# A change to a kernel

A Trainium2 kernel in raw Bass. Each change is traced through the code before it is run; then its result is given, and at the end why.

## The inputs

From the reference program:

~~~python
kernel_name = 'mk_audio_tower_d1_tok_audfeat1024_r4_69e794'
~~~

The reference program's inputs, by name, type and shape:

~~~text
x: float32 [32, 750, 256]
L0_tok_h0: float32 [8]
L0_attn_Wk: float32 [256, 256]
L0_attn_Wr: float32 [256, 256]
L0_attn_Wo: float32 [256, 256]
L0_attn_time_decay: float32 [256]
L0_attn_time_first: float32 [256]
L0_ffn_router_w: float32 [256, 8]
L0_ffn_router_b: float32 [8]
L0_ffn_W1: float32 [8, 256, 1024]
L0_ffn_b1: float32 [8, 1024]
L0_ffn_W2: float32 [8, 1024, 256]
L0_ffn_b2: float32 [8, 256]
~~~

## The kernel

This version passes the check below. Parts that the changes do not touch are left out, as marked.

~~~python
from contextlib import ExitStack
import concourse.bass as bass
from concourse import mybir
ALU = mybir.AluOpType
ACT = mybir.ActivationFunctionType
F32 = mybir.dt.float32
F32R = mybir.dt.float32r
BF16 = mybir.dt.bfloat16
I32 = mybir.dt.int32
U32 = mybir.dt.uint32
AX = mybir.AxisListType
P = 128
B, T_IN, C = 32, 750, 256
# ... lines 14 to 19 left out
HC = C // P
SEQ = 2 * HC
TP = T + 1
REST = T - P
# ... lines 24 to 32 left out
PAIR_TOK = 2 * T
E, FF = 8, 1024
# ... lines 35 to 44 left out
ROW = C + 3
# ... lines 46 to 50 left out
WROW = 2 * FF + FC * C + FC
PIECE = (2 * FF + FC * C) // FC
W2AT, B1AT = 2 * FF, 2 * FF + FC * C
# ... lines 54 to 61 left out
SETUP = BAND1 + BAND2 + (K_FIRST * P + K_REST * REST) + R * C + LIST // P // FILL * LW + 3 * C
# ... lines 63 to 65 left out
class Pair:
    def __init__(self, q):
        self.q, self.s = q, q % 2
    def at(self, per_pair, more=0):
        return self.q * per_pair + more
    def slot_at(self, per_use, more=0):
        return self.q // 2 * per_use + more
# ... lines 73 to 77 left out
class Tables:
    def __init__(self, nc, ctx):
# ... lines 80 to 86 left out
        self.ident = sb("ident", [P, P])
        self.h = sb("h", [P, 3 * PAIRS, C])
# ... lines 89 to 92 left out
        with nc.sbuf_tensor("frames", [P, 4 * NKI * C], F32) as self.frames, nc.sbuf_tensor("setup", [P, SETUP], F32) as self.setup:
# ... lines 94 to 96 left out
        assert B1AT + 2 * HC * TS == 4 * NKI * C and B1AT <= SETUP
# ... lines 98 to 104 left out
        def sem(name):
            return ctx.enter_context(nc.semaphore(name))
        self.idx_ready = sem("idx_ready")
        self.listed = [sem("listed0"), sem("listed1")]
        self.rows_stored = [sem(f"rows_stored{s}") for s in range(XS)]
        self.placing, self.choice = sem("placing"), sem("choice")
        self.xt_done, self.xhi_done, self.xlo_done = sem("xt_done"), sem("xhi_done"), sem("xlo_done")
        self.whi_done, self.wlo_done = sem("whi_done"), sem("wlo_done")
        self.w_in, self.tid_in, self.x_in = ([sem(f"{n}{s}") for s in range(2)] for n in ("w_in", "tid_in", "x_in"))
# ... lines 114 to 137 left out
def rounds(body, drain):
    def pairs(i):
        return [Pair(i - lag) if 0 <= i - lag < PAIRS else None for lag in range(STEPS)]
# ... lines 141 to 144 left out
def tokens_to_experts(nc, x, taps, taps_down, wkT, wrT, woT, decay, first, rw, rb, ew, out, rows, lists, tables):
# ... lines 146 to 150 left out
    def sem(name):
        return ctx.enter_context(nc.semaphore(name))
    with ctx:
        wk, wr, wo = sb("wk", [P, HC, C]), sb("wr", [P, HC, C]), sb("wo", [P, HC, C])
# ... lines 155 to 160 left out
        for n in (BAND1, BAND2, K_FIRST * P, K_REST * REST, R * C, LIST // P // FILL * LW, 3 * C):
# ... lines 162 to 164 left out
        nobody, xn = nobody.bitcast(U32), xn.rearrange("p (t c) -> p t c", c=C)
        ident = tables.ident
        before, ones = sb("before", [P, P], BF16), sb("ones", [P, P], BF16)
# ... lines 168 to 174 left out
        st1, st2 = sb("st1", [P, 3, 6]), sb("st2", [P, 3, 6])
        mv1, mv2 = sb("mv1", [P, 3, 2]), sb("mv2", [P, 3, 2])
        lv1, rs1, nb1 = (sb(n, [P, 3]) for n in ("lv1", "rs1", "nb1"))
        lv2, rs2, nb2 = (sb(n, [P, 3]) for n in ("lv2", "rs2", "nb2"))
# ... lines 179 to 191 left out
        oT = sb("oT", [P, HC, PAIR_TOK])
        h1 = sb("h1", [P, 2, 3, C])
# ... lines 194 to 196 left out
            sb(n, [P, 3, E]) for n in ("lg", "eq", "cand", "oh1", "lg2", "cand2", "oh2", "place", "pl1", "pl2"))
        sel = sb("sel", [P, 3, E], BF16)
        m1, m2, i1, i2, dm, ed, ed1 = (sb(n, [P, 3]) for n in ("m1", "m2", "i1", "i2", "dm", "ed", "ed1"))
        slots = tables.slots
        reach_i, nth_i = sb("reach_i", [P, E, DEEP], I32), sb("nth_i", [P, AHEAD], I32)
        whole, behind = sb("whole", [P, E, DEEP]), sb("behind", [P, AHEAD, E, DEEP])
        at, group = sb("at", [P, AHEAD]), sb("group", [P, AHEAD])
        reg = sb("reg", [P, E])
        ej, part, found = tables.ej, tables.part, tables.found
        conv_ps, wo_ps, kr_ps = ps("conv_ps", 2), ps("wo_ps", 2), [ps("kr_ps0"), ps("kr_ps1")]
        tp_ps, cnt_ps = ps("tp_ps"), ps("cnt_ps")
        x2_ps = tp_ps[:, 0:3 * P], wo_ps[:, 512:512 + 3 * P]
        lg_ps = cnt_ps[:, 0:24].rearrange("p (t e) -> p t e", e=E)
        rank_ps, tot_ps = cnt_ps[:, 32:56], cnt_ps[:, 64:72]
        params, loaded = sem("params"), sem("loaded")
        iotas, consts, bands, filt_done, ready = sem("iotas"), sem("consts"), sem("bands"), sem("filt_done"), sem("ready")
        setup_act, pads = sem("setup_act"), sem("pads")
        seeded = sem("seeded")
        x_loaded = [sem("x_loaded0"), sem("x_loaded1")]
        h1_stored = [sem("h1_stored0"), sem("h1_stored1")]
# ... lines 217 to 223 stand in the diff
        diffs, clamped, exps, state = sem("diffs"), sem("clamped"), sem("exps"), sem("state")
        inv_ready, o_ready, wo_done = sem("inv_ready"), sem("o_ready"), sem("wo_done")
        xn2_ready, t2T_done, t2T_taken = sem("xn2_ready"), sem("t2T_done"), sem("t2T_taken")
        lg_done, gate_exp, rank_done = sem("lg_done"), sem("gate_exp"), sem("rank_done")
        choice, placing = tables.choice, tables.placing
        early = sem("early")
        xt_done, xhi_done, xlo_done = tables.xt_done, tables.xhi_done, tables.xlo_done
# ... lines 231 to 237 stand in the diff
        @block.sync
        def _(sp):
            for dst, src, step in ((band1, taps, 2), (band2, taps_down, 1)):
                sp.dma_start(dst[0:KM, :], bass.AP(src.tensor, src.offset, [[step, KM], [1, dst.shape[1]]])).then_inc(bands, 16)
            sp.dma_start(dec[:, :], decay).then_inc(params, 16)
            sp.dma_start(u[:, :], first).then_inc(params, 16)
            def load(q):
                if q.q >= 2:
                    sp.wait_ge(conv_done, q.at(1, -1))
                for b in range(2):
                    for lo, n in ((0, K_FIRST), (K_FIRST, K_REST)):
                        src = x[q.at(2, b), STARTS[lo]:STARTS[lo] + n * P, :].rearrange("(s p) c -> p s c", p=P)
                        sp.dma_start(xin[:, q.s, b, lo:lo + n], src).then_inc(x_loaded[q.s], 16)
            load(Pair(0))
            for dst, src in ((wk, wkT), (wr, wrT), (wo, woT), (rws, rw)):
                sp.dma_start(dst[:, :, :], src.rearrange("(k p) n -> p k n", p=P)).then_inc(loaded, 16)
            sp.dma_start(rbs[:, :], rb.rearrange("(a k) -> a k", a=1).partition_broadcast(P)).then_inc(loaded, 16)
            load(Pair(1))
            sp.wait_ge(pads, 2)
            for f in range(FILL):
                sp.dma_start(lists.rearrange("(f p n) a -> f p (n a)", p=P, f=FILL)[f], nobody[:, :]).then_inc(zeroed, 16)
            sp.dma_start(rows[NTOK:NTOK + 1, :], zrow[0:1, 0:ROW]).then_inc(zeroed, 16)
            sp.dma_start(out[NTOK:NTOK + TS, :].rearrange("(p r) c -> p (r c)", p=P),
                         zrow[:, :]).then_inc(zeroed, 16)
# ... lines 262 to 268 stand in the diff
                sp.wait_ge(placing, q.at(N_PLACE, 7))
                put(q, rows, xs[:, q.q % XS], rows_stored[q.q % XS])
            def body(p0, p1, p2, p3, p4):
                if p0.q + 2 < PAIRS:
                    load(Pair(p0.q + 2))
                if p2:
                    put_h1(p2)
                if p4:
                    put_rows(p4)
            def drain(p1, p2, p3, p4):
                if p4:
                    put_rows(p4)
                if p2:
                    put_h1(p2)
            rounds(body, drain)
            sp.wait_ge(zeroed, 16 * (FILL + 2))
            for s in range(2):
                sp.wait_ge(h1_stored[s], 16 * (PAIRS // 2))
        @block.gpsimd
        def _(pool):
            pool.iota(diag[:, :], [[1, P]], base=0, channel_multiplier=-1).then_inc(iotas, 1)
            pool.iota(eid_i[:, :], [[1, E]], base=0, channel_multiplier=0).then_inc(iotas, 1)
            pool.iota(reg_i[:, :], [[REG, E]], base=0, channel_multiplier=0).then_inc(iotas, 1)
            pool.iota(tok_i[:, :, :], [[PAIR_TOK, PAIRS], [P, 3]], base=0, channel_multiplier=1).then_inc(iotas, 1)
            pool.iota(tables.jcol_i[:, 0:NB], [[1, NB]], base=-AHEAD, channel_multiplier=0).then_inc(iotas, 1)
            pool.iota(tables.jcol_i[:, NB:NC], [[1, NC - NB]], base=0, channel_multiplier=0).then_inc(iotas, 1)
            pool.iota(tables.lim_i[:, :], [[TS, MAXT]], base=TS, channel_multiplier=0).then_inc(iotas, 1)
            pool.iota(tables.part_i[:, 0:R], [[1, R]], base=0, channel_multiplier=R).then_inc(iotas, 1)
            pool.iota(tables.part_i[:, R:R + 1], [[0, 1]], base=0, channel_multiplier=1).then_inc(iotas, 1)
            pool.iota(reach_i[:, :, :], [[REG, E], [TS, DEEP]], base=TS, channel_multiplier=0).then_inc(iotas, 1)
            pool.iota(nth_i[:, :], [[1, AHEAD]], base=0, channel_multiplier=0).then_inc(iotas, 1)
            pool.memset(zrow[:, :], 0.0).then_inc(pads, 1)
            pool.memset(nobody[:, :], NTOK).then_inc(pads, 1)
            pool.memset(c_eps[:, :], EPS).then_inc(pads, 1)
            pool.memset(es[:, 0, :, 0:1], 0.0).then_inc(pads, 1)
            pool.memset(es[:, 1, :, 0:1], 1.0).then_inc(pads, 1)
            pool.memset(c_one[:, :, :], 1.0).then_inc(pads, 1)
            pool.memset(c_before[:, :, :], BEFORE).then_inc(pads, 1)
            pool.wait_ge(pads, 7)
            def seeds(q):
                pool.wait_ge(kr_taken, q.at(4, 2))
                pool.tensor_tensor(kpad[:, q.s, :, 0:1], kpad[:, q.s, :, 1:2], c_before[:, :, :], ALU.add).then_inc(seeded, 1)
                pool.wait_ge(kr_taken, q.at(4, 4))
# ... lines 312 to 318 stand in the diff
                    pool.wait_ge(listed[s], 96 * len(range(s, KNOWN, 2)))
                fetch.tokens(t0)
                fetch.tokens(t1)
                h_read(2 * R * ROW + WROW)
                fetch.weights(t0)
            def first_rows(j, blocks):
                for s in range(XS):
                    pool.wait_ge(rows_stored[s], 16 * len(range(s, KNOWN, XS)))
                pool.wait_ge(tables.tid_in[j.s], 16)
                h_read(2 * R * ROW)
                fetch.rows(j, blocks, KNOWN * PAIR_TOK)
            def second_weights():
                h_read(2 * (R * ROW + WROW))
                fetch.weights(t1)
            def body(p0, p1, p2, p3, p4):
                if p1:
                    seeds(p1)
                if p4 and p4.q == KNOWN:
                    first_lists()
                if p4 and p4.q == KNOWN + 1:
                    first_rows(t0, range(0, 3))
                if p4 and p4.q == KNOWN + 2:
                    first_rows(t0, range(3, R))
                    first_rows(t1, range(0, 2))
                if p4 and p4.q == KNOWN + 3:
                    first_rows(t1, range(2, R))
                if p4:
                    fetch.scatter(p4)
            def drain(p1, p2, p3, p4):
                if p1:
                    seeds(p1)
                    second_weights()
                if p4.q < PAIRS - 1:
                    fetch.scatter(p4)
            pool.wait_ge(zeroed, 16 * (FILL + 2))
            pool.wait_ge(consts, 7)
            rounds(body, drain)
        @block.scalar
        def _(act):
            act.preload_act_table_set("natural_log_exp_and_others")
            act.wait_ge(params, 32)
            act.activation(nw[:, :], dec[:, :], ACT.Exp).then_inc(setup_act, 1)
            act.wait_ge(consts, 8)
            def hidden_in(q):
# ... lines 363 to 368 stand in the diff
                act.wait_ge(kr_done, q.at(4, j + 1))
                act.activation(dst, kr_ps[k][:, 0:PAIR_TOK].rearrange("p (b t) -> p b t", b=2), ACT.Copy).then_inc(kr_taken, 1)
            def root(q, stats, n, at, var, lv, rs, done):
                act.wait_ge(stats, q.at(n, at))
                act.activation(lv[:, :], var, ACT.Ln, bias=c_eps[:, 0:1]).then_inc(done, 1)
                act.wait_ge(done, q.at(2, 1))
                act.activation(rs[:, :], lv[:, :], ACT.Exp, scale=-0.5).then_inc(done, 1)
# ... lines 376 to 382 stand in the diff
                for t in range(3):
                    act.activation(xn[:, t, :], tile_of_h(q, t), ACT.Identity,
# ... lines 385 to 390 stand in the diff
                                   bias=nb2[:, t:t + 1], scale=rs2[:, t:t + 1]).then_inc(xn2_ready, 1)
            def xnT_in(q):
                act.wait_ge(kr_done, q.at(4))
                for k in range(HC):
                    act.wait_ge(t1_done, q.at(HC, k + 1))
                    act.activation(xnT[:, k, :], kr_ps[k][:, 0:PAIR_TOK], ACT.Copy).then_inc(t1_taken, 1)
            def x2T_in(q):
                act.wait_ge(lg_done, q.at(1))
                for k in range(HC):
                    act.wait_ge(t2T_done, q.at(HC, k + 1))
                    act.activation(x2T[:, k, :], x2_ps[k], ACT.Copy).then_inc(t2T_taken, 1)
            def gate(q):
                act.wait_ge(choice, q.at(N_CHOICE, 10))
                act.wait_ge(placing, q.at(N_PLACE))
                act.activation(ed[:, :], dm[:, :], ACT.Exp).then_inc(gate_exp, 1)
            def sigmoid_exp(q):
                act.wait_ge(kr_taken, q.at(4, 4))
                act.wait_ge(state, q.at(N_STATE))
                act.activation(er[:, :, :], v[:, q.s, :, 1:TP], ACT.Exp, scale=-1.0).then_inc(er_ready, 1)
            def decays(q):
                act.wait_ge(diffs, q.at(N_DIFF, 2))
# ... lines 412 to 416 left out
                act.wait_ge(state, q.at(N_STATE))
# ... lines 418 to 422 left out
            def log_sigmoid(q):
                act.wait_ge(state, q.at(N_STATE, 1))
                act.activation(lner[:, :, :], er[:, :, :], ACT.Ln).then_inc(inv_ready, 1)
            def log_divisor(q):
                act.wait_ge(state, q.at(N_STATE, 3))
                act.activation(lnd[:, :, :], den[:, :, :], ACT.Ln).then_inc(inv_ready, 1)
            def inverse(q):
                act.wait_ge(state, q.at(N_STATE, 5))
                act.wait_ge(o_ready, q.at(1))
                act.activation(inv[:, :, :], lsum[:, :, :], ACT.Exp, scale=-1.0).then_inc(inv_ready, 1)
            def first_weights(pieces):
                act.wait_ge(tables.w_in[0], 16)
                act.wait_ge(conv_done, PAIRS)
                for k in pieces:
                    act.activation(tables.whi0[:, k * PIECE:(k + 1) * PIECE], tables.raw[:, 0, k * PIECE:(k + 1) * PIECE], ACT.Copy).then_inc(whi_done, 1)
            def first_rows():
                for k in range(HC):
                    act.wait_ge(xt_done, k + 1)
                    act.activation(tables.xhi0[:, k, :], xt[k], ACT.Copy).then_inc(xhi_done, 1)
            def body(p0, p1, p2, p3, p4):
                hidden_in(p0)
                if p4:
                    gate(p4)
                if p1:
                    kr(p1, 0)
                if p3:
                    norm_2(p3)
                if p1:
                    kr(p1, 1)
                if p2:
                    inverse(p2)
                if p3:
                    x2T_in(p3)
                root_1(p0)
                if p1:
                    kr(p1, 2)
                    kr(p1, 3)
                norm_1(p0)
                if p1:
                    sigmoid_exp(p1)
                    decays(p1)
# ... lines 464 to 469 stand in the diff
                    root_2(p2)
            def drain(p1, p2, p3, p4):
                if p4:
                    gate(p4)
                if p1:
                    kr(p1, 0)
                if p3:
                    norm_2(p3)
                if p1:
                    kr(p1, 1)
                if p2:
                    inverse(p2)
                if p3:
                    x2T_in(p3)
                if p1:
                    kr(p1, 2)
                    kr(p1, 3)
                    sigmoid_exp(p1)
                    decays(p1)
# ... lines 489 to 494 stand in the diff
                    first_rows()
                if p2:
                    root_2(p2)
            rounds(body, drain)
        @block.tensor
        def _(pe):
            pe.wait_ge(bands, 32)
            mats = []
            for s, start in enumerate(STARTS):
                o, n = (0, P) if s < K_FIRST else (P, REST)
                dst = conv_ps[:, s * P:(s + 1) * P] if s < K_FIRST else conv_ps[:, 512 + (s - K_FIRST) * REST:512 + (s - K_FIRST + 1) * REST]
                for q in range(NKM):
                    a = P + start - 2 * KM * q + LEFT
                    if 0 < a < BAND1 - P:
                        b = 2 * KM + 2 * o - KM * q
                        mats.append((dst, band1[0:KM, a:a + P], band2[0:KM, b:b + 2 * n:2], s))
            for i, (dst, lhs, rhs, s) in enumerate(mats):
                last = pe.matmul(dst, lhs, rhs, start=i == 0 or mats[i - 1][3] != s, stop=i == len(mats) - 1 or mats[i + 1][3] != s)
            last.then_inc(filt_done, 1)
            pe.wait_ge(ready, 2)
            pe.wait_ge(consts, 4)
            def transposes(src, dst, done, k):
                for t in range(3):
                    last = pe.transpose(dst[:, t * P:(t + 1) * P], src[:, t, k * P:(k + 1) * P], ident[:, :])
                last.then_inc(done, 1)
            def parts(b):
                low, high = ([(filt[:, s, o:o + REST], s) for s in HALVES[o // REST]] for o in (0, REST))
                return low, high, [(filt_rest[:, s, :], K_FIRST + s) for s in range(K_REST)]
            def conv(q):
                pe.wait_ge(x_loaded[q.s], q.slot_at(64, 64))
                pe.wait_ge(h_taken, q.at(1))
                thirds = [(b, part) for b in range(2) for part in parts(b)]
                for t in range(3):
                    for n in range(HALF_N):
                        for half, (b, part) in enumerate(thirds[2 * t:2 * t + 2]):
                            if n < len(part):
                                weights, block = part[n]
                                last = pe.matmul(conv_ps[half * REST:(half + 1) * REST, t * C:(t + 1) * C], weights, xin[:, q.s, b, block, :],
                                                 start=n == 0, stop=n == len(part) - 1)
# ... lines 534 to 545 stand in the diff
                pe.wait_ge(kr_taken, q.at(4, max(0, j - 1)))
                m = j % 2
                for k in range(HC):
                    last = pe.matmul(kr_ps[m][:, 0:PAIR_TOK], (wk, wr)[j // 2][:, k, m * P:(m + 1) * P], xnT[:, k, :],
                                     start=k == 0, stop=k == HC - 1)
                last.then_inc(kr_done, 1)
            def ranks(q):
                pe.wait_ge(placing, q.at(N_PLACE))
                pe.wait_ge(choice, q.at(N_CHOICE, N_CHOICE))
                flat = sel[:, :, :].rearrange("p t e -> p (t e)")
                pe.matmul(rank_ps[:, 2 * E:3 * E], ones[:, :], flat[:, 0:E], start=True, stop=False, skip_group_check=True)
                pe.matmul(rank_ps[:, E:3 * E], ones[:, :], flat[:, 0:2 * E], start=False, stop=False, skip_group_check=True)
                pe.matmul(rank_ps, before[:, :], flat, start=False, stop=True, skip_group_check=True)
                for t in range(3):
                    last = pe.matmul(tot_ps, ones[:, :], sel[:, t, :], start=t == 0, stop=t == 2)
                last.then_inc(rank_done, 1)
            def transpose_1(q):
                pe.wait_ge(xn_ready, q.at(3, 3))
                pe.wait_ge(kr_taken, q.at(4))
                for k in range(HC):
                    transposes(xn, kr_ps[k], t1_done, k)
            def transpose_2(q):
                pe.wait_ge(xn2_ready, q.at(3, 3))
                pe.wait_ge(t2T_taken, q.at(HC))
                for k in range(HC):
                    transposes(xs[:, q.q % XS], x2_ps[k], t2T_done, k)
            def first_rows():
                pe.wait_ge(h_taken, PAIRS)
                pe.wait_ge(tables.x_in[0], 16 * R)
                for k in range(HC):
                    for r in range(R):
                        last = pe.transpose(xt[k][:, r * P:(r + 1) * P], tables.xg[:, 0, r, k * P:(k + 1) * P], ident[:, :])
                    last.then_inc(xt_done, 1)
            def logits(q):
                pe.wait_ge(t2T_taken, q.at(HC, HC))
                if q.q:
                    pe.wait_ge(placing, q.at(N_PLACE, 2 - N_PLACE))
                for t in range(3):
                    for k in range(HC):
                        last = pe.matmul(cnt_ps[:, t * E:(t + 1) * E], x2T[:, k, t * P:(t + 1) * P], rws[:, k, :],
                                         start=k == 0, stop=k == HC - 1)
                last.then_inc(lg_done, 1)
            def body(p0, p1, p2, p3, p4):
                conv(p0)
                if p1:
                    if p1.q == 0:
                        pe.wait_ge(loaded, 16 * 5)
                    kr(p1, 0)
                if p4:
                    ranks(p4)
                if p1:
                    kr(p1, 1)
                    kr(p1, 2)
                if p3:
                    transpose_2(p3)
                if p1:
                    kr(p1, 3)
# ... lines 603 to 608 stand in the diff
                if p1:
                    kr(p1, 0)
                if p4:
                    ranks(p4)
                if p1:
                    kr(p1, 1)
                    kr(p1, 2)
                if p3:
                    transpose_2(p3)
                if p1:
                    kr(p1, 3)
# ... lines 620 to 625 stand in the diff
            rounds(body, drain)
        @block.vector
        def _(dve):
            dve.wait_ge(iotas, 4)
            dve.tensor_scalar(ident[:, :], diag[:, :], 0.0, None, ALU.is_equal).then_inc(consts, 1)
            dve.tensor_scalar(before[:, :], diag[:, :], 0.0, None, ALU.is_gt).then_inc(consts, 1)
            dve.memset(ones[:, :], 1.0).then_inc(consts, 1)
            dve.memset(wseq[:, :, :], 0.0).then_inc(consts, 1)
            dve.tensor_copy(eid[:, :], eid_i[:, :]).then_inc(consts, 1)
            dve.tensor_copy(ends[:, :], reg_i[:, :]).then_inc(consts, 1)
            dve.tensor_copy(tid[:, :, :, :], tok_i[:, :, :].unsqueeze(3).to_broadcast([P, PAIRS, 3, LW])).then_inc(consts, 1)
            dve.wait_ge(params, 32)
            dve.wait_ge(setup_act, 1)
            dve.tensor_scalar(w[:, :], nw[:, :], -1.0, None, ALU.mult).then_inc(consts, 1)
            dve.wait_ge(filt_done, 1)
            dve.tensor_copy(filt[:, :, :], conv_ps[:, 0:K_FIRST * P].rearrange("p (s t) -> p s t", t=P)).then_inc(ready, 1)
            rest = conv_ps[:, 512:512 + K_REST * REST].rearrange("p (s t) -> p s t", t=REST)
            dve.tensor_copy(filt_rest[:, :, :], rest).then_inc(ready, 1)
            dve.wait_ge(consts, 8)
            for k in range(HC):
                dve.tensor_scalar(wseq[:, 2 * k:2 * k + 2, :], wseq[:, 2 * k:2 * k + 2, :], w[:, k:k + 1], None, ALU.add).then_inc(consts, 1)
# ... lines 647 to 654 left out
            dve.wait_ge(consts, 16)
            dve.wait_ge(pads, 7)
            dve.wait_ge(loaded, 16 * 5)
            def flat(a):
                return a.rearrange("p a t -> p (a t)")
            def over_e(a):
                return a.unsqueeze(2).to_broadcast([P, 3, E])
            def over_t(a):
                return a.unsqueeze(1).to_broadcast([P, 3, E])
            def chosen(q, k):
                dve.wait_ge(choice, q.at(N_CHOICE, k))
            def placed(q, k):
                dve.wait_ge(placing, q.at(N_PLACE, k))
            def statistic_1(q, t):
                if t == 0:
                    dve.wait_ge(h_taken, q.at(1, 1))
                    dve.wait_ge(ln1, q.at(N_LN1))
                dve.bn_stats(st1[:, t, :], tile_of_h(q, t)).then_inc(ln1, 1)
            def mean_1(q, t):
                dve.wait_ge(ln1, q.at(N_LN1, t + 1))
# ... lines 675 to 684 stand in the diff
                dve.wait_ge(used, q.at(3))
                dve.scalar_tensor_tensor(out=nb[:, :], in0=mv[:, :, 0], scalar=-1.0, in1=rs[:, :], op0=ALU.mult, op1=ALU.mult).then_inc(done, 1)
            def shift_1(q):
                shift(q, mv1, rs1, nb1, rstd1, xn_ready, ln1)
            def shift_2(q):
                shift(q, mv2, rs2, nb2, rstd2, xn2_ready, ln2)
            def running_max(q):
                dve.wait_ge(kr_taken, q.at(4, 2))
                dve.wait_ge(seeded, q.at(2, 1))
                dve.wait_ge(diffs, q.at(N_DIFF))
                dve.tensor_tensor_scan(flat(pp[:, :, :]), flat(wseq[:, :, :]), flat(kpad[:, q.s]), NEG, ALU.add, ALU.max).then_inc(diffs, 1)
            def difference(q):
                dve.wait_ge(clamped, q.at(4))
                dve.wait_ge(exps, q.at(N_EXP))
                dve.wait_ge(diffs, q.at(N_DIFF, 1))
                dve.tensor_tensor(dl[:, :, :], kpad[:, q.s, :, 1:TP], pp[:, :, 0:T], ALU.subtract).then_inc(diffs, 1)
            def sigmoid_divisor(q):
                dve.wait_ge(er_ready, q.at(1, 1))
                dve.tensor_scalar(flat(er[:, :, :]), flat(er[:, :, :]), EMAX, 1.0, ALU.min, ALU.add).then_inc(state, 1)
            def weights_sum(q):
                dve.wait_ge(exps, q.at(N_EXP, 1))
                dve.tensor_tensor_scan(flat(sb_[:, :, :]), flat(e1s), flat(e2s), 0.0, ALU.mult, ALU.add).then_inc(state, 1)
            def divisor(q):
                dve.wait_ge(inv_ready, q.at(N_INV))
                dve.wait_ge(exps, q.at(N_EXP, N_EXP))
                dve.wait_ge(state, q.at(N_STATE, 2))
                dve.scalar_tensor_tensor(out=den[:, :, :], in0=ey[:, :, :], scalar=CAP, in1=sb_[:, :, 0:T],
                                         op0=ALU.min, op1=ALU.add).then_inc(state, 1)
            def value_now(q):
                dve.wait_ge(kr_taken, q.at(4, 4))
                dve.wait_ge(exps, q.at(N_EXP, N_EXP))
                dve.wait_ge(state, q.at(N_STATE))
                dve.scalar_tensor_tensor(out=t2[:, :, :], in0=ey[:, :, :], scalar=CAP, in1=v[:, q.s, :, 1:TP],
                                         op0=ALU.min, op1=ALU.mult).then_inc(state, 1)
            def log_sum(q):
                dve.wait_ge(inv_ready, q.at(N_INV, 2))
                dve.tensor_tensor(flat(lsum[:, :, :]), flat(lnd[:, :, :]), flat(lner[:, :, :]), ALU.add).then_inc(state, 1)
            def weighted(q):
                dve.wait_ge(exps, q.at(N_EXP, 1))
                dve.wait_ge(seeded, q.at(2, 2))
                dve.wait_ge(state, q.at(N_STATE))
                dve.tensor_tensor(flat(e2sv[:, :, :]), flat(e2s), flat(v[:, q.s]), ALU.mult).then_inc(state, 1)
            def weighted_sum(q):
                dve.wait_ge(state, q.at(N_STATE, 6))
                dve.tensor_tensor_scan(flat(sa[:, :, :]), flat(e1s), flat(e2sv[:, :, :]), 0.0, ALU.mult, ALU.add).then_inc(state, 1)
            def numerator(q):
                dve.wait_ge(state, q.at(N_STATE, 7))
                dve.wait_ge(o_ready, q.at(1))
                dve.tensor_tensor(num[:, :, :], t2[:, :, :], sa[:, :, 0:T], ALU.add).then_inc(state, 1)
            def output(q):
                dve.wait_ge(state, q.at(N_STATE, N_STATE))
# ... lines 736 to 746 stand in the diff
                dve.tensor_tensor(lg[:, :, :], lg_ps, over_t(rbs[:, :]), ALU.add).then_inc(choice, 1)
            def best(q):
                chosen(q, 1)
                dve.tensor_reduce(m1[:, :], lg[:, :, :], AX.X, ALU.max).then_inc(choice, 1)
            def is_best(q):
                chosen(q, 2)
                dve.tensor_tensor(eq[:, :, :], lg[:, :, :], over_e(m1[:, :]), ALU.is_equal).then_inc(choice, 1)
            def best_numbers(q):
                chosen(q, 3)
                dve.scalar_tensor_tensor(out=cand[:, :, :], in0=eq[:, :, :], scalar=-float(E), in1=over_t(eid[:, :]),
                                         op0=ALU.mult, op1=ALU.add).then_inc(choice, 1)
            def first_number(q):
                chosen(q, 4)
                dve.tensor_reduce(i1[:, :], cand[:, :, :], AX.X, ALU.min).then_inc(choice, 1)
            def is_first(q):
                chosen(q, 5)
                if q.q:
                    placed(q, 5 - N_PLACE)
                dve.tensor_tensor(oh1[:, :, :], cand[:, :, :], over_e(i1[:, :]), ALU.is_equal).then_inc(choice, 1)
            def other_logits(q):
# ... lines 767 to 777 left out
            def first_expert(q):
                dve.wait_ge(rows_stored[q.q % XS], q.q // XS * 16)
                dve.tensor_scalar(xs[:, q.q % XS, :, C + 2], i1[:, :], float(E), None, ALU.add).then_inc(choice, 1)
# ... lines 781 to 802 left out
            def whole_tiles():
                placed(Pair(KNOWN - 1), 2)
# ... lines 805 to 862 left out
            def first_gate(q):
                placed(q, 4)
                dve.reciprocal(xs[:, q.q % XS, :, C], ed1[:, :]).then_inc(placing, 1)
            def second_gate(q):
                placed(q, 6)
                dve.tensor_tensor(xs[:, q.q % XS, :, C + 1], ed[:, :], xs[:, q.q % XS, :, C], ALU.mult).then_inc(placing, 1)
# ... lines 869 to 876 left out
            def body(p0, p1, p2, p3, p4):
# ... lines 878 to 910 left out
                if p1:
                    running_max(p1)
                if p4 and p4.q == KNOWN - 1:
                    first_list_rows()
                    first_numbers()
                if p4:
                    second_places(p4)
                if p3:
                    lg_in(p3)
                if p1:
                    difference(p1)
                if p3:
                    best(p3)
                if p4:
                    gate_sum(p4)
                    first_places(p4)
                if p3:
                    is_best(p3)
                if p4:
                    first_gate(p4)
                if p1:
# ... lines 932 to 939 stand in the diff
                    first_number(p3)
                if p2:
                    statistic_2(p2, 0)
                if p3:
                    is_first(p3)
                if p2:
                    statistic_2(p2, 1)
                if p3:
                    other_logits(p3)
                if p2:
                    statistic_2(p2, 2)
                if p4:
                    first_slots(p4)
                if p3:
                    second(p3)
                if p4:
                    second_slots(p4)
                if p2:
                    mean_2(p2, 0)
                if p3:
# ... lines 960 to 982 left out
            def drain(p1, p2, p3, p4):
# ... lines 984 to 1015 left out
                    region()
                    first_weights(range(2, 3))
                if p3 and not p2:
                    first_weights(range(6, FC))
                    first_rows()
                if p3:
                    lg_in(p3)
                    best(p3)
                    is_best(p3)
                    best_numbers(p3)
                    first_number(p3)
                    is_first(p3)
                    other_logits(p3)
                    second(p3)
                    is_second_best(p3)
                    margin(p3)
                    first_expert(p3)
                    second_numbers(p3)
                    second_number(p3)
                    is_second(p3)
                    selected(p3)
# ... lines 1037 to 1043 stand in the diff
                        mean_2(p2, t)
                if p1:
                    weights_sum(p1)
                    divisor(p1)
                    value_now(p1)
                    log_sum(p1)
            rounds(body, drain)
class Tile:
    def __init__(self, n):
        self.n, self.s, self.i = n, n % 2, (n + 1) % 4
        self.r = SIZES[n] if self.exists() else R
        self.col = {R: 0, RH: NB}[self.r] + SIZES[:max(n, 0)].count(self.r)
    def number(self):
        return self.n
    def first(self):
        return self.n == 0
    def last(self):
        return self.n == NT - 1
    def nxt(self):
        return Tile(self.n + 1)
    def prev(self):
# ... lines 1065 to 1079 left out
    def at(self, per, more=0):
        return self.n * per + more
# ... lines 1082 to 1090 left out
def experts(nc, ew, b2, out, rows, lists, tables):
# ... lines 1092 to 1096 left out
    def sem(name):
        return ctx.enter_context(nc.semaphore(name))
    with ctx:
# ... lines 1100 to 1102 left out
        b1, b2s = sb("b1", [P, 2, FC]), sb("b2s", [P, 2, C])
# ... lines 1104 to 1107 left out
        ysum, yout = sb("ysum", [P, 2, R, C]), sb("yout", [P, 2, R, C])
# ... lines 1109 to 1113 left out
        idx_ready, w_in, tid_in, x_in, waits_over = tables.idx_ready, tables.w_in, tables.tid_in, tables.x_in, sem("waits_over")
        b2_in, y_sent = ([sem(f"{n}{s}") for s in range(2)] for n in ("b2_in", "y_sent"))
        xt_done, xhi_done, xlo_done = tables.xt_done, tables.xhi_done, tables.xlo_done
        whi_done, wlo_done, b1_done = tables.whi_done, tables.wlo_done, sem("b1_done")
        tab = sem("tab")
        hp_done, hid_done, hhi_done, hlo_done = sem("hp_done"), sem("hid_done"), sem("hhi_done"), sem("hlo_done")
        acc_done, y_taken, y_ready, marks = sem("acc_done"), sem("y_taken"), sem("y_ready"), sem("marks")
        N_MARK = 6
        ident, ends, region, onesE = tables.ident, tables.ends, tables.region, tables.ones[:, 0:E]
# ... lines 1123 to 1136 left out
        def acc_of(j, r):
            bank, half = (r, 0) if j.last() else (r // 2, r % 2)
            return acc[j.s][bank][:, half * C:(half + 1) * C]
        block = ctx.enter_context(nc.Block(no_gpsimd_drain=True))
        @block.gpsimd
        def _(pool):
# ... lines 1143 to 1151 left out
            def first():
                fetch.scatter(Pair(PAIRS - 1))
# ... lines 1154 to 1206 left out
        def _(act):
            def x_high(j, k):
                act.wait_ge(xt_done, j.at(HC, k + 1))
                act.activation(xhi[j.s][:, k, 0:j.r * P], xt[k][:, 0:j.r * P], ACT.Copy).then_inc(xhi_done, 1)
            def w_high(j, k):
# ... lines 1212 to 1214 left out
                act.activation(whi[j.s][:, a], raw[:, j.s, a], ACT.Copy).then_inc(whi_done, 1)
            def gated(j):
                act.wait_ge(marks, j.at(N_MARK, N_MARK))
                act.wait_ge(y_sent[j.s], j.rows_in_slot())
                for r in range(j.r):
                    act.wait_ge(y_taken, j.rows(r + 1))
                    act.activation(yout[:, j.s, r, :], ysum[:, j.s, r, :], ACT.Copy, scale=gate[:, j.i, r:r + 1]).then_inc(y_ready, 1)
# ... lines 1222 to 1248 left out
        def _(pe):
            def transposes(j):
                pe.wait_ge(x_in[j.s], j.rows_in_slot(j.r))
                pe.wait_ge(xlo_done, j.at(HC))
                for k in range(HC):
                    for r in range(j.r):
                        last = pe.transpose(xt[k][:, r * P:(r + 1) * P], xg[:, j.s, r, k * P:(k + 1) * P], ident[:, :])
                    last.then_inc(xt_done, 1)
            def up(j, c):
# ... lines 1258 to 1263 left out
                for k in range(HC):
                    at = k * FF + c * P
                    for w_, x_ in ((whi, xhi), (wlo, xhi), (whi, xlo)):
                        last = pe.matmul(hp[c % 2][:, 0:j.r * P], w_[j.s][:, at:at + P], x_[j.s][:, k, 0:j.r * P], start=n == 0, stop=n == 3 * HC - 1)
                        n += 1
                last.then_inc(hp_done, 1)
            def down(j, c):
                pe.wait_ge(hlo_done, j.at(FC, c + 1))
                pe.wait_ge(wlo_done, j.at(FC, 5 + c * C // PIECE))
                if c == 0 and j.prev().exists() and j.prev().prev().exists():
                    pe.wait_ge(y_taken, j.prev().rows())
                at = W2AT + c * C
                for r in range(j.r):
                    for n, (h_, w_) in enumerate(((hhi, whi), (hhi, wlo), (hlo, whi))):
                        last = pe.matmul(acc_of(j, r), h_[:, c % 4, r * P:(r + 1) * P], w_[j.s][:, at:at + C],
                                         start=c == 0 and n == 0 and (r % 2 == 0 or j.last()), stop=c == FC - 1 and n == 2 and (r % 2 == 1 or r == j.r - 1), skip_group_check=True)
                if c == FC - 1:
                    last.then_inc(acc_done, 1)
# ... lines 1282 to 1290 left out
            def down_last():
                pe.wait_ge(hlo_done, LAST.at(FC, FC))
                pe.wait_ge(wlo_done, LAST.at(FC, FC))
                for r in range(LAST.r):
                    for c in (FC - 2, FC - 1):
                        at = W2AT + c * C
                        for n, (h_, w_) in enumerate(((hhi, whi), (hhi, wlo), (hlo, whi))):
                            last = pe.matmul(acc_of(LAST, r), h_[:, c % 4, r * P:(r + 1) * P], w_[LAST.s][:, at:at + C],
                                             start=False, stop=c == FC - 1 and n == 2, skip_group_check=True)
                    last.then_inc(acc_done, 1)
# ... lines 1301 to 1303 left out
        def _(dve):
# ... lines 1305 to 1313 left out
            def mark(j):
# ... lines 1315 to 1323 left out
                dve.scalar_tensor_tensor(out=gA[:, m], in0=xg[:, j.s, m, C + 2], scalar=e_j, in1=xg[:, j.s, m, C],
                                         op0=ALU.is_equal, op1=ALU.mult).then_inc(marks, 1)
                dve.scalar_tensor_tensor(out=gB[:, m], in0=xg[:, j.s, m, C + 2], scalar=e_j, in1=xg[:, j.s, m, C + 1],
# ... lines 1327 to 1551 left out
def kernel(x, L0_tok_h0, L0_attn_Wk, L0_attn_Wr, L0_attn_Wo, L0_attn_time_decay, L0_attn_time_first,
# ... lines 1553 to 1559 left out
    w2 = arr(L0_ffn_W2).reshape(E, FC, P, C).transpose(0, 2, 1, 3).reshape(E, P, FC * C)
# ... lines 1561 to 1575 left out
    out = nc.dram_tensor("out_rows", (NTOK + TS, C), F32, kind="ExternalOutput").ap()
    audio_tower(nc, **args, out=out)
    r = run_bass_kernel_spmd(nc, [arrays], core_ids=[0])
    return r.results[0]["out_rows"][0:NTOK].reshape(B, T, C)
~~~

## The check

Each version is built for the chip and then run in the instruction-level simulator with its race detector on. The run must end, and the outputs must be finite and agree with the reference within bounds. A version can fail by a data race, a semaphore race, a deadlock, NaN or inf, wrong values, a read of memory that it has not written, or a refusal by the build. The simulator fills memory that was never written with NaN and refuses most reads of bytes that still belong to an earlier tile. The race detector takes semaphore waits and drains, with what follows from them, as order. Queue order serves between TensorE's matmuls and transposes, except in the row-tile case below; on another engine it does not order a compute instruction's write after an earlier compute instruction's read, whatever the distance. It also counts as data races, when nothing orders them, two engines on one PSUM bank and 32-partition quadrant, reads included; two matmuls from different row tiles of one tiling mode into one bank and quadrant; and two Pool instructions in which different Q7 cores both read or both write the same 16 partitions, the cores being counted from each operand's start partition. A wait on an engine's compute instruction covers its earlier compute instructions. Most reads of SBUF or PSUM bytes last written under another tensor's name are refused, padding included.

## Change 1, to the kernel above

~~~diff
--- before.py
+++ after.py
@@ -217,7 +217,7 @@
         rows_stored, listed = tables.rows_stored, tables.listed
         zeroed = sem("zeroed")
         conv_done, h_taken = sem("conv_done"), sem("h_taken")
-        ln1, ln2 = sem("ln1"), sem("ln2")
+        ln1, ln2, h1_in = sem("ln1"), sem("ln2"), sem("h1_in")
         rstd1, rstd2 = sem("rstd1"), sem("rstd2")
         xn_ready, t1_done, t1_taken = sem("xn_ready"), sem("t1_done"), sem("t1_taken")
         kr_done, kr_taken, er_ready = sem("kr_done"), sem("kr_taken"), sem("er_ready")
@@ -231,7 +231,7 @@
         whi_done, wlo_done = tables.whi_done, tables.wlo_done
         t0 = Tile(0)
         xt = [conv_ps[:, 512 * k:512 * k + TS] for k in range(HC)]
-        N_LN1, N_LN2, N_DIFF, N_EXP, N_STATE, N_INV, N_CHOICE = 7, 8, 2, 3, 8, 3, 15
+        N_LN1, N_LN2, N_DIFF, N_EXP, N_STATE, N_INV, N_CHOICE = 7, 7, 2, 3, 8, 3, 15
         def tile_of_h(q, t):
             return h[:, q.at(3, t), :]
         block = ctx.enter_context(nc.Block(no_gpsimd_drain=True))
@@ -262,7 +262,7 @@
             def put(q, dst, src, done):
                 sp.dma_start(dst[q.at(PAIR_TOK):q.at(PAIR_TOK, PAIR_TOK), :].rearrange("(t p) c -> p t c", p=P), src).then_inc(done, 16)
             def put_h1(q):
-                sp.wait_ge(ln2, q.at(N_LN2, 1))
+                sp.wait_ge(h1_in, q.at(1, 1))
                 put(q, out, h1[:, q.s], h1_stored[q.s])
             def put_rows(q):
                 sp.wait_ge(choice, q.at(N_CHOICE, 11))
@@ -312,7 +312,7 @@
                 pool.tensor_tensor(v[:, q.s, :, 0:1], v[:, q.s, :, 1:2], c_one[:, :, :], ALU.mult).then_inc(seeded, 1)
             fetch, t1 = Fetch(pool, tables, ew, rows, lists), t0.nxt()
             def h_read(words):
-                pool.wait_ge(ln2, Pair((words - 1) // (3 * C)).at(N_LN2, 1))
+                pool.wait_ge(wo_done, Pair((words - 1) // (3 * C)).at(1, 1))
             def first_lists():
                 pool.wait_ge(tables.idx_ready, AHEAD)
                 for s in range(2):
@@ -363,6 +363,10 @@
                 act.wait_ge(conv_done, q.at(1, 1))
                 act.activation(h[:, q.at(3):q.at(3, 3), :], conv_ps[:, 0:3 * C].rearrange("p (t c) -> p t c", c=C),
                                ACT.Copy).then_inc(h_taken, 1)
+            def h1_from(q):
+                act.wait_ge(wo_done, q.at(1, 1))
+                act.wait_ge(h1_stored[q.s], q.slot_at(16))
+                act.activation(h1[:, q.s], wo_ps[:, 0:3 * C].rearrange("p (t c) -> p t c", c=C), ACT.Copy).then_inc(h1_in, 1)
             def kr(q, j):
                 k = j % 2
                 dst = (kpad[:, q.s, 2 * k:2 * k + 2, 1:TP], v[:, q.s, 2 * k:2 * k + 2, 1:TP])[j // 2]
@@ -376,7 +380,7 @@
             def root_1(q):
                 root(q, ln1, N_LN1, 6, mv1[:, :, 1], lv1, rs1, rstd1)
             def root_2(q):
-                root(q, ln2, N_LN2, 7, mv2[:, :, 1], lv2, rs2, rstd2)
+                root(q, ln2, N_LN2, 6, mv2[:, :, 1], lv2, rs2, rstd2)
             def norm_1(q):
                 act.wait_ge(ln1, q.at(N_LN1, N_LN1))
                 act.wait_ge(t1_done, q.at(HC))
@@ -385,6 +389,7 @@
                                    bias=nb1[:, t:t + 1], scale=rs1[:, t:t + 1]).then_inc(xn_ready, 1)
             def norm_2(q):
                 act.wait_ge(ln2, q.at(N_LN2, N_LN2))
+                act.wait_ge(h1_in, q.at(1, 1))
                 act.wait_ge(rows_stored[q.q % XS], q.q // XS * 16)
                 for t in range(3):
                     act.activation(xs[:, q.q % XS, t, 0:C], h1[:, q.s, t, :], ACT.Identity,
@@ -464,6 +469,8 @@
                     now(p1)
                     log_sigmoid(p1)
                 xnT_in(p0)
+                if p2:
+                    h1_from(p2)
                 if p1:
                     log_divisor(p1)
                 if p2:
@@ -489,6 +496,9 @@
                     now(p1)
                     log_sigmoid(p1)
                     first_weights(range(0, 3))
+                if p2:
+                    h1_from(p2)
+                if p1:
                     log_divisor(p1)
                 if p2 and not p1:
                     first_weights(range(3, FC))
@@ -534,12 +544,19 @@
                 last.then_inc(conv_done, 1)
             def project(q):
                 pe.wait_ge(o_ready, q.at(1, 1))
-                pe.wait_ge(ln2, q.at(N_LN2))
-                pe.wait_ge(t2T_taken, q.at(HC))
                 for t in range(3):
                     for k in range(HC):
-                        last = pe.matmul(wo_ps[:, t * C:(t + 1) * C], oT[:, k, t * P:(t + 1) * P], wo[:, k, :], start=k == 0, stop=k == HC - 1)
+                        last = pe.matmul(wo_ps[:, t * C:(t + 1) * C], oT[:, k, t * P:(t + 1) * P], wo[:, k, :], start=False, stop=k == HC - 1,
+                                         skip_group_check=True)
                 last.then_inc(wo_done, 1)
+            def carry(q):
+                pe.wait_ge(h1_in, q.at(1))
+                if q.q:
+                    pe.wait_ge(ln2, q.at(N_LN2, 3 - N_LN2))
+                pe.wait_ge(t2T_taken, q.at(HC))
+                pe.wait_ge(h_taken, q.at(1, 1))
+                for t in range(3):
+                    pe.matmul(wo_ps[:, t * C:(t + 1) * C], ident[:, :], tile_of_h(q, t), start=t != 1, stop=False, skip_group_check=True)
             def kr(q, j):
                 if j == 0:
                     pe.wait_ge(t1_taken, q.at(HC, HC))
@@ -603,6 +620,7 @@
                 if p3:
                     logits(p3)
                 if p2:
+                    carry(p2)
                     project(p2)
                 transpose_1(p0)
             def drain(p1, p2, p3, p4):
@@ -620,6 +638,7 @@
                 if p3:
                     logits(p3)
                 if p2:
+                    carry(p2)
                     project(p2)
                 if p1:
                     first_rows()
@@ -675,10 +694,11 @@
                 dve.bn_aggr(mv1[:, t, :], st1[:, t, :]).then_inc(ln1, 1)
             def statistic_2(q, t):
                 if t == 0:
-                    dve.wait_ge(ln2, q.at(N_LN2, 1))
-                dve.bn_stats(st2[:, t, :], h1[:, q.s, t, :]).then_inc(ln2, 1)
+                    dve.wait_ge(wo_done, q.at(1, 1))
+                    dve.wait_ge(ln2, q.at(N_LN2))
+                dve.bn_stats(st2[:, t, :], wo_ps[:, t * C:(t + 1) * C]).then_inc(ln2, 1)
             def mean_2(q, t):
-                dve.wait_ge(ln2, q.at(N_LN2, t + 2))
+                dve.wait_ge(ln2, q.at(N_LN2, t + 1))
                 dve.bn_aggr(mv2[:, t, :], st2[:, t, :]).then_inc(ln2, 1)
             def shift(q, mv, rs, nb, roots, used, done):
                 dve.wait_ge(roots, q.at(2, 2))
@@ -736,11 +756,6 @@
                 dve.wait_ge(inv_ready, q.at(N_INV, N_INV))
                 dve.wait_ge(wo_done, q.at(1))
                 dve.tensor_tensor(flat(oT[:, :, :]), flat(num[:, :, :]), flat(inv[:, :, :]), ALU.mult).then_inc(o_ready, 1)
-            def residual(q):
-                dve.wait_ge(wo_done, q.at(1, 1))
-                dve.wait_ge(h1_stored[q.s], q.slot_at(16))
-                dve.tensor_tensor(h1[:, q.s], wo_ps[:, 0:3 * C].rearrange("p (t c) -> p t c", c=C),
-                                  h[:, q.at(3):q.at(3, 3), :], ALU.add).then_inc(ln2, 1)
             def lg_in(q):
                 dve.wait_ge(lg_done, q.at(1, 1))
                 chosen(q, 0)
@@ -932,8 +947,6 @@
                     sigmoid_divisor(p1)
                 if p3:
                     best_numbers(p3)
-                if p2:
-                    residual(p2)
                 if p4:
                     second_gate(p4)
                 if p3:
@@ -1037,7 +1050,6 @@
                 if p2 and not p1:
                     first_weights(range(3, 6))
                 if p2:
-                    residual(p2)
                     for t in range(3):
                         statistic_2(p2, t)
                     for t in range(3):
~~~

### Trace

1. The hunks in order:
 - New semaphore h1_in.
 - N_LN2 goes from 8 to 7.
 - put_h1 waits on h1_in instead of ln2.
 - Pool's h_read waits on wo_done instead of ln2.
 - ACT gains h1_from, which copies wo_ps columns 0 to 767 into h1[:, q.s].
 - root_2 waits for ln2 offset 6 instead of 7, and norm_2 also waits on h1_in.
 - ACT's body calls h1_from(p2) after xnT_in(p0). Its drain calls it after first_weights.
 - PE's project uses start=False and loses its ln2 and t2T_taken waits. A new carry matmuls ident by h into wo_ps before it.
 - carry(p2) is called before project(p2) in body and drain.
 - DVE's statistic_2 reads wo_ps instead of h1, waiting on wo_done and ln2. mean_2's offset drops by one.
 - residual and both its calls are removed.

2. Shapes. PAIR_TOK = 2 * T, and three tiles of P rows hold a pair, so PAIR_TOK is 384, T is 192 and REST is 64. wo_ps has two banks of 512 fp32 columns. Tile t=0 takes columns 0–255 and t=1 takes 256–511, both in bank 0. t=2 takes 512–767 in bank 1. x2_ps[1] is wo_ps[:, 512:896], also bank 1.

3. Does `start=t != 1` with project's start=False sum correctly? At t=0 the start clears the bits of bank 0 and sets columns 0–255. At t=1 there is no start, so columns 256–511 find clear bits and overwrite. At t=2 the start does the same for bank 1. Every project matmul then finds set bits and adds. The Trainium skill's PSUM page gives this rule: `first_mm` clears a whole bank over the written quadrants, and a matmul without it overwrites where the bit is clear. The sum is h + oT·wo, as residual made it. Operands are fp32 in SBUF and the output is PSUM.

4. Count of ln2 per pair: three bn_stats, three bn_aggr and one shift make 7. statistic_2 t ends at t+1, mean_2(t) waits t+1, root_2 waits 6, norm_2 waits 7. All of these agree with N_LN2 = 7.

5. Could carry overwrite wo_ps while it is still read? For pair q it waits on h1_in ≥ q, the ACT copy of pair q-1. It waits on ln2 ≥ 7q-4 = 7(q-1)+3, all three bn_stats of pair q-1. It waits on t2T_taken ≥ 2q, ACT's read of x2_ps for pair q-1. For q=0 the guard skips ln2 and the others are at 0. All readers are covered before the PE write.

6. Could transpose_2 of pair q hit bank 1 before the stats or the copy are done? It waits xn2_ready 3q+3. norm_2(q) precedes that and waits ln2 = 7(q+1) and h1_in ≥ q+1. Both reads of pair q are finished.

7. h1 as a buffer. h1_from(q) waits h1_stored[q.s] ≥ 16·(q//2), the earlier DMA of that slot. The earlier ACT read, norm_2(q-2), is ahead on the same queue, which alone does not order the later write. However xn2_ready feeds transpose_2(q-2), which precedes project(q) on PE, and h1_from waits wo_done ≥ q+1. That orders it. put_h1 and norm_2 both wait on h1_in ≥ q+1 before reading.

8. Deadlock? In the step with p2=q, PE runs carry(q) after logits(q-1). It needs x2T_in(q-1), which stands before h1_from(q) on ACT, and h1_in ≥ q from the previous step. ACT's xnT_in(p0) needs transpose_1(p0), which follows project(q). Project needs o_ready from DVE's output(q), whose call in the body stands on omitted lines. The removed residual call already waited wo_done at an earlier DVE point, so statistic_2 demands it no earlier. No cycle appears in the printed lines.

9. h reads and Pool. The h read moved from DVE to PE's carry, ahead of project, so wo_done covers it. bn_stats of pair q over h on DVE comes before that pair's own chain to o_ready, so it is covered as well.

10. Now the two new readers of wo_ps. DVE: `dve.wait_ge(wo_done, q.at(1, 1))`, then `dve.bn_stats(st2[:, t, :], wo_ps[:, t * C:(t + 1) * C])` for t = 0, 1, 2. ACT: `act.wait_ge(wo_done, q.at(1, 1))`, then h1_stored, then the activation over `wo_ps[:, 0:3 * C]`. Both touch banks 0 and 1 on all 128 partitions after the same semaphore value. Is one ordered after the other?

11. From DVE to ACT, with q=0 at step 2 (p0=2, p1=1). Before h1_from(0), the latest visible DVE event in this step that ACT waits on is log_sigmoid's `state, q.at(N_STATE, 1)`, sigmoid_divisor(1). In the DVE body sigmoid_divisor(p1) stands before statistic_2(p2, 0), so it does not cover the stats. xnT_in(2) waits t1_done from transpose_1(2), which waits xn_ready and kr_taken, both of ACT. carry(0) and project(0) wait on nothing from statistic_2(0). The part of decays to now left out shows no ln2 wait in the printed lines.

12. From ACT to DVE. statistic_2 waits only wo_done and ln2 ≥ 7q. Between sigmoid_divisor and the stats, DVE's printed calls wait on choice and placing, gate work of p3 and p4 done earlier on ACT. h1_in is waited on by SP, ACT and PE, never by DVE in a printed line. ACT's next products after h1_from, such as log_divisor's inv_ready, serve log_sum, called after the stats in the drain; its body call is omitted.

13. A middle pair, q=5, has the same edges with larger numbers. The drain has the same shape: h1_from(p2) follows log_sigmoid and first_weights, while DVE runs statistic_2 directly after the omitted and printed p3 work. No edge closes it there either.

14. Does a read against a read matter? The Trainium skill's PSUM page states that ScalarE reading and VectorE reading one bank and quadrant together raises a collision. The detector counts reads too. The removed residual was the sole reader of the projection; the stats then read h1 in SBUF, so this pairing is new.

15. Weighing: accumulation, counts, slot reuse and progress all hold. ACT's h1_from and DVE's bn_stats share both wo_ps banks with only wo_done in common, for every pair. The forecast is a data race by PSUM bank conflict, met first at pair 0. The remaining doubt lies in the omitted ACT and DVE lines.

Verdict before the run: it fails with a data race (chance of passing: 6 in 100).

### Result

The version failed with a data race.

~~~text
PsumBankConflict: PSUM bank conflict (core 0): Activation READ(wo_ps) and the earlier DVE READ(wo_ps) both use PSUM bank 2, partitions 0-31, and nothing orders them: the earlier instruction is DVE instruction #55 and engine Activation is only synchronized with DVE instructions through #53.
Prior Instruction I-3075 : DVE BNStats out=[dt.float32@st2_set+6:[[18, 128], [1, 6]]] in=[dt.float32@wo_ps_set+256:[[1024, 128], [1, 256]]]  update:S[ln2]++1
Current Instruction I-777 : ACT Activation wait:S[h1_stored0]>=0 out=[dt.float32@h1_set:[[1536, 128], [1, 768]]] in=[dt.float32@wo_ps_set:[[1024, 128], [1, 768]], 0, 1, 0] func=ActivationFunctionType.Copy  update:S[h1_in]++1
~~~

## Trying a fix

Steps 10 to 12 found it: I-3075 is `statistic_2` at t=1, DVE #55, while Activation's I-777, `h1_from`, is synchronized through #53. A repair that keeps both reads must order them; waiting on `h1_in` in DVE avoids stalling ACT's drain copy before `first_weights(range(3, FC))`.

~~~diff
--- before.py
+++ after.py
@@ -695,5 +695,5 @@
             def statistic_2(q, t):
                 if t == 0:
-                    dve.wait_ge(wo_done, q.at(1, 1))
+                    dve.wait_ge(h1_in, q.at(1, 1))
                     dve.wait_ge(ln2, q.at(N_LN2))
                 dve.bn_stats(st2[:, t, :], wo_ps[:, t * C:(t + 1) * C]).then_inc(ln2, 1)
~~~

`h1_in` at q+1 follows ACT's copy, which itself waited for `wo_done`, so all three statistics come after both. `carry` still waits for both readers. The new risk is a cycle: before `h1_from` ACT needs `sigmoid_divisor(p1)`, printed before the statistics in the body and likely so in the drain, while `log_sum(p1)` comes later. The counts stay unchanged. Left-out waits and a fault hidden until now are the remaining doubt. Chance of passing: 83 in 100.

The patched version passed the check.

The pass confirms that making `statistic_2` wait on `h1_in` cures the race: both reads remain, now in order. It does not show whether the last pair raced before the patch, which rests on DVE's left-out `first_weights` body. The patch gives up starting the statistics before ACT's copy has ended, and leaves `norm_2`'s own `h1_in` wait implied by `ln2`. The patched version was not run on a chip.

## Why change 1 failed

The rule that decides the case is in the message and in the Trainium skill's PSUM page: two engines on one bank and quadrant must be ordered, reads included. Before the change, `residual` alone read the projection, and the statistics read `h1` in SBUF. A run on a chip would be harmed if the reads overlapped: the page measured the collision error and wrong data for ScalarE-read with VectorE-read.

The trace in hindsight. Steps 10 to 12 decided it for pair 0, and the result settles that pair alone.

Step 12 is wrong where it says of `choice` and `placing` "gate work of p3 and p4 done earlier on ACT". Every printed increment of both is on DVE, and at pair 0 p3 and p4 are absent. The conclusion stands.

Step 13's "no edge closes it there either" rests on left-out lines for the last pair: DVE's `first_weights` body, which stands before the statistics in the drain, is not printed. Step 13 also misreads printed lines there. For the last pair p1 is absent, so in that drain step `h1_from(p2)` follows no `log_sigmoid` or `first_weights` and runs ahead of ACT's `first_weights(range(3, FC))`, while DVE's `first_weights(range(3, 6))` stands just before the statistics. Step 15's "for every pair" is therefore not shown for the last pair.

The recounted 7 increments of `ln2`, 7q-4 = 7(q-1)+3 and the column ranges hold. The patched version keeps the seeded accumulation of step 3.

To carry over. When a change gives a PSUM bank and quadrant a second reader on another engine, check that one read is ordered after the other, directly or through other waits, because a shared wait on the producing matmul does not order the two reads.
